# A change to a kernel

A Trainium2 kernel in raw Bass. Each change is traced through the code before it is run; then its result is given, and at the end why.

## The inputs

From the reference program:

~~~python
kernel_name = 'mk_decoder_preln_d1_seqx_r8_0d26a7'
~~~

The reference program's inputs, by name, type and shape:

~~~text
x: float32 [4, 256, 256]
ctx_1024: float32 [4, 256, 128]
L0_attn_q_w: float32 [256, 256]
L0_attn_q_b: float32 [256]
L0_attn_k_w: float32 [256, 256]
L0_attn_k_b: float32 [256]
L0_attn_v_w: float32 [256, 256]
L0_attn_v_b: float32 [256]
L0_attn_o_w: float32 [256, 256]
L0_attn_o_b: float32 [256]
L0_xattn_Wq: float32 [128, 128]
L0_xattn_bq: float32 [128]
L0_xattn_Wk: float32 [128, 128]
L0_xattn_bk: float32 [128]
L0_ffn_W1: float32 [1024, 256]
L0_ffn_W2: float32 [256, 1024]
L0_ffn_W3: float32 [1024, 256]
~~~

## The kernel

This version passes the check below. Parts that the changes do not touch are left out, as marked.

~~~python
# ... lines 1 to 8 stand in the diff
    TOK, D = x.shape
    T = TOK // P
    B = 4
    S = TOK // B
    G, TG = 2, T // 2
    N = TG * P
    K = D // P
    HD = 16
    HC = P // HD
    H = w1T.shape[1]
    J = H // P
    LN_EPS, Z_EPS = 1e-5, 1e-6
    RSQRT_SEED = 0x5F3759DF
# ... lines 22 to 24 left out
    ctx = ExitStack()
    with ctx:
        def sb(name, shape, dt=f32):
            return ctx.enter_context(nc.sbuf_tensor(name, shape, dt))
        def sem(name):
            return ctx.enter_context(nc.semaphore(name))
        res = sb("res", [P, T, D])
        ln = sb("ln", [P, T, D])
# ... lines 33 to 37 left out
        kvs = sb("kvs", [P, T, 2 * K, KVW])
        ctx_sb = sb("ctx_sb", [P, TOK])
        ek = ctx_sb[:, :].rearrange("p (t c) -> p t c", c=D)
        wqkv = [sb("wqkv_hi", [P, K, 3 * D], f32r), sb("wqkv_lo", [P, K, 3 * D], f32r)]
        wqkv_raw = kvs[:, :, :, :].rearrange("p t c w -> p (t c w)")[:, 0:K * 3 * D].rearrange(
            "p (k n) -> p k n", k=K)
        wo = sb("wo", [P, K, D])
        wxq = sb("wxq", [P, 2, P])
        xqk = sb("xqk", [P, B, 2, S])
        att = xqk
        attT = sb("attT", [P, B, K, S])
        w13_raw = sb("w13_raw", [P, 2, H])
        w13 = [sb("w13_hi", [P, 2, K, H], f32r), sb("w13_lo", [P, 2, K, H], f32r)]
        w2a = sb("w2a", [P, J, D])
        w2b = sb("w2b", [P, J, D])
        w2s = [sb("w2s_hi", [P, 2, D], f32r), sb("w2s_lo", [P, 2, D], f32r)]
        w2 = [sb("w2_hi", [P, J, D], f32r), sb("w2_lo", [P, J, D], f32r)]
        kvx = sb("kvx", [P, B, K, P + HC])
# ... lines 56 to 77 stand in the diff
        zs = sb("zs", [P, K, HC])
        rz = sb("rz", [P, K, HC])
        bank = [ctx.enter_context(nc.psum_tensor(f"bank{i}", [P, 512], f32)) for i in range(8)]
        ring_at = {"wide": 0, "up": 0, "late": 0}
        RINGS = {"wide": (0, 1, 2, 3, 4, 5, 6, 7), "up": (0, 1, 2), "late": (3, 4, 5)}
        ACC = (6, 7)
        where = {}
        before = {}
        last_in = [None] * 8
        def place(unit, ring):
            b = RINGS[ring][ring_at[ring] % len(RINGS[ring])] if isinstance(ring, str) else ring
# ... lines 89 to 101 stand in the diff
        xqk_done = sem("xqk_done")
        max_done = sem("max_done")
        exp_done = sem("exp_done")
        att_done = sem("att_done")
# ... lines 106 to 114 left out
        attn_done = sem("attn_done")
        aT_done = sem("aT_done")
        xob_done = sem("xob_done")
        x1_done = sem("x1_done")
        x2_done = sem("x2_done")
        ready = sem("ready")
        wqkv_hi = sem("wqkv_hi_done")
        wqkv_lo = sem("wqkv_lo_done")
# ... lines 123 to 129 left out
        silu_done = sem("silu_done")
        hid_done = sem("hid_done")
        hid_hi = sem("hid_hi_done")
        hid_lo = sem("hid_lo_done")
        out_done = sem("out_done")
        stored = sem("stored")
        def emptied(unit):
            kind, n = unit
# ... lines 138 to 151 stand in the diff
            for j in range(J):
                place(("gate", g * J + j), "up")
# ... lines 154 to 160 stand in the diff
        def _(sp):
            def load(name, dst, src):
                sp.dma_start(dst, src).then_inc(loaded[name], 16)
# ... lines 164 to 172 stand in the diff
                for k in range(K):
                    n = 2 * i + k
                    if n >= 2:
                        sp.wait_ge(w13_lo, n - 1)
                        sp.wait_ge(w13_hi, n - 1)
                    load(f"{m}{k}", w13_raw[:, n % 2, :], w[k * P:(k + 1) * P, :])
            ot = tiles(out)
            for n in range(2 * G):
                sp.wait_ge(out_done, n + 1)
                sp.dma_start(ot[:, 2 * n:2 * n + 2, :], res[:, 2 * n:2 * n + 2, :]).then_inc(stored, 16)
# ... lines 183 to 195 stand in the diff
                nc.gpsimd.tensor_tensor(half, half, ob[:, :].unsqueeze(1).to_broadcast([P, TG, D]),
                                        ALU.add).then_inc(xob_done, 1)
            residual_bias(0)
            pool.wait_ge(loaded["w2"], 16)
            src, dst = w2a, w2b
            for s, step in enumerate((1, 2, 4)):
# ... lines 202 to 205 left out
                nc.gpsimd.tensor_tensor(o[:, :, 0, :], a[:, :, 0, :], a[:, :, 1, :], ALU.add).then_inc(fly, 1)
# ... lines 207 to 209 left out
                    residual_bias(1)
            for n in range(4):
                pool.wait_ge(w2s_hi, n + 1)
                if n:
# ... lines 214 to 221 stand in the diff
                                                w13[0][:, m // 2, m % 2, :], ALU.subtract).then_inc(w13_lo, 1)
            for i in range(G * J):
                pool.wait_ge(hid_done, i + 1)
                pool.wait_ge(hid_hi, i + 1)
                if i >= 3:
                    pool.wait_ge(mm["down"], i - 2)
                nc.gpsimd.tensor_tensor(hs[1][:, i % 3, :], hid[:, i % 2, :], hs[0][:, i % 3, :],
                                        ALU.subtract).then_inc(hid_lo, 1)
        @block.scalar
# ... lines 231 to 258 stand in the diff
                                     ACT.Identity, bias=xqb[:, which:which + 1]).then_inc(xqk_done, 1)
            def softmax_exp(b):
                act.wait_ge(max_done, b + 1)
                for i in range(2):
                    last = nc.scalar.activation(att[:, b, i, :], bank[where["energy", b]][:, i * S:(i + 1) * S],
                                                ACT.Exp, bias=nmx[:, b, i:i + 1], accum_out=sums[:, b, i:i + 1])
                last.then_inc(exp_done, 1)
            def turn_hi(layer, n):
                act.wait_ge(mm[f"lnT{layer}"], n + 1)
                copy(lnT[0][:, n // 2, n % 2, :], bank[where[f"lnT{layer}", n]][:, :], turned_hi[layer])
# ... lines 269 to 274 stand in the diff
            def turn_att(b):
                act.wait_ge(mm["attT"], b + 1)
                copy(attT[:, b, :, :].rearrange("p k s -> p (k s)"), bank[where["attT", b]][:, :], attT_done)
# ... lines 278 to 284 stand in the diff
                g, m = n // 2, n % 2
                src = bank[where["q", n]][:, :]
                nc.scalar.activation(eq[:, m, :], src, ACT.Relu, scale=-1.0, bias=qbn[:, m:m + 1]).then_inc(q_clamped, 1)
                nc.scalar.activation(qp[:, g, m, :], src, ACT.Identity, bias=qb1[:, m:m + 1])
                act.wait_ge(q_clamped, n + 1)
                nc.scalar.activation(eq[:, m, :], eq[:, m, :], ACT.Exp, scale=-1.0).then_inc(q_exp, 1)
            def k_part(t):
                act.wait_ge(kv_done, t + 1)
                if t >= TG:
                    act.wait_ge(k_done, t - TG + 1)
                e = ek[:, t % TG, :]
                nc.scalar.activation(e.rearrange("p (k c) -> p k c", k=K), kvs[:, t, 0:K, 0:P],
                                     ACT.Relu, scale=-1.0, bias=one[:, 0:1]).then_inc(k_clamped, 1)
                act.wait_ge(k_clamped, t + 1)
                nc.scalar.activation(e, e, ACT.Exp, scale=-1.0).then_inc(k_exp, 1)
            def split_w13(m):
                act.wait_ge(loaded[("w10", "w11", "w30", "w31")[m]], 16)
                copy(w13[0][:, m // 2, m % 2, :], w13_raw[:, m % 2, :], w13_hi)
            def split_w2(n):
                act.wait_ge(fly, 6)
                if n:
                    act.wait_ge(mm["w2h"], n)
                    act.wait_ge(w2s_lo, n)
                copy(w2s[0][:, :, :], w2b[:, 2 * n:2 * n + 2, :], w2s_hi)
            def turned_w2(n):
                act.wait_ge(mm["w2h"], n + 1)
                nc.scalar.activation(w2[0][:, 2 * n:2 * n + 2, :].rearrange("p j d -> p (j d)"),
                                     bank[where["w2h", n]][:, :], ACT.Copy, scale=HAD_SCALE).then_inc(w2_hi, 1)
            def silu(i):
                act.wait_ge(mm["gate"], i + 1)
                if i >= 2:
                    act.wait_ge(hid_done, i - 1)
                nc.scalar.activation(gated[:, i % 2, :], bank[where["gate", i]][:, :], ACT.Silu).then_inc(silu_done, 1)
            def hidden_hi(i):
                act.wait_ge(hid_done, i + 1)
# ... lines 320 to 376 stand in the diff
        def _(dve):
            links = [0]
            def link(ins):
                links[0] += 1
# ... lines 381 to 420 stand in the diff
                nc.vector.tensor_tensor(lnT[1][:, n // 2, n % 2, :], bank[where[f"lnT{layer}", n]][:, :],
                                        lnT[0][:, n // 2, n % 2, :].bitcast(f32),
                                        ALU.subtract).then_inc(turned_lo[layer], 1)
            def row_max(b):
                dve.wait_ge(mm["energy"], b + 1)
                nc.vector.reduce_max(nmx[:, b, :], bank[where["energy", b]][:, :].rearrange("p (i s) -> p i s", i=2),
                                     AX.X, negate=True).then_inc(max_done, 1)
            def softmax_norm(b):
                dve.wait_ge(exp_done, b + 1)
                link(nc.vector.reciprocal(rsum[:, b, :], sums[:, b, :]))
                settle()
                for i in range(2):
                    last = nc.vector.tensor_scalar(att[:, b, i, :], att[:, b, i, :], rsum[:, b, i:i + 1], None, ALU.mult)
                last.then_inc(att_done, 1)
# ... lines 435 to 438 left out
            def kv_bias(t):
                dve.wait_ge(mm["kv"], t + 1)
                nc.vector.tensor_tensor(kvs[:, t, :, 0:P], bank[where["kv", t]][:, :].rearrange("p (c w) -> p c w", w=P),
                                        kvb[:, :].rearrange("p (c w) -> p c w", w=P), ALU.add).then_inc(kv_done, 1)
            def k_elu(t):
                dve.wait_ge(k_exp, t + 1)
                k1 = kvs[:, t, 0:K, 0:P]
                nc.vector.tensor_tensor(k1, ek[:, t % TG, :].rearrange("p (k c) -> p k c", k=K), k1,
                                        ALU.max).then_inc(k_done, 1)
            def kv_blocks(b):
                dve.wait_ge(mm["kvm"], b + 1)
                src = bank[where["kvm", b]][:, 0:K * KVW].rearrange("p (k w) -> p k w", k=K)
                nc.vector.tensor_tensor(kvx[:, b, :, 0:P], src[:, :, 0:P],
                                        headmask.unsqueeze(1).to_broadcast([P, K, P]), ALU.mult)
                nc.vector.tensor_tensor(kvx[:, b, :, P:P + HC], src[:, :, P:P + 1].to_broadcast([P, K, HC]),
                                        headcols.unsqueeze(1).to_broadcast([P, K, HC]), ALU.mult).then_inc(kvx_done, 1)
            def attn_rows(t):
                dve.wait_ge(mm["attn"], t + 1)
                src = bank[where["attn", t]][:, 0:K * (P + HC)].rearrange("p (k w) -> p k w", k=K)
                link(nc.vector.tensor_scalar(zs[:, :, :], src[:, :, P:P + HC], Z_EPS, None, ALU.add))
                settle()
                link(nc.vector.reciprocal(rz[:, :, :], zs[:, :, :]))
                settle()
                nc.vector.tensor_tensor(ln[:, t, :].rearrange("p (k h e) -> p k h e", k=K, h=HC),
                                        src[:, :, 0:P].rearrange("p k (h e) -> p k h e", h=HC),
                                        rz[:, :, :].unsqueeze(3).to_broadcast([P, K, HC, HD]),
                                        ALU.mult).then_inc(attn_done, 1)
            def add_residual(kind, n, done):
                dve.wait_ge(mm[kind], n + 1)
                two = res[:, 2 * n:2 * n + 2, :].rearrange("p t c -> p (t c)")
                nc.vector.tensor_tensor(two, bank[where[kind, n]][:, :], two, ALU.add).then_inc(done, 1)
            def w2_low(n):
                dve.wait_ge(w2_hi, n + 1)
                dve.wait_ge(mm["w2h"], n + 1)
                nc.vector.scalar_tensor_tensor(out=w2[1][:, 2 * n:2 * n + 2, :].rearrange("p j d -> p (j d)"),
                                               in0=bank[where["w2h", n]][:, :], scalar=HAD_SCALE,
                                               in1=w2[0][:, 2 * n:2 * n + 2, :].rearrange("p j d -> p (j d)").bitcast(f32),
                                               op0=ALU.mult, op1=ALU.subtract).then_inc(w2_lo, 1)
            def hidden(i):
                dve.wait_ge(silu_done, i + 1)
                dve.wait_ge(mm["lin"], i + 1)
# ... lines 480 to 482 left out
                nc.vector.tensor_tensor(hid[:, i % 2, :], bank[where["lin", i]][:, :], gated[:, i % 2, :],
                                        ALU.mult).then_inc(hid_done, 1)
            def output(n):
# ... lines 486 to 530 stand in the diff
                    k_elu(t - 1)
            k_elu(T - 1)
# ... lines 533 to 564 stand in the diff
                    output(0)
                    output(1)
            output(2)
            output(3)
        @block.tensor
        def _(pe):
            def claim(*unit):
                if before[unit] is not None:
                    pe.wait_ge(*emptied(before[unit]))
                return bank[where[unit]]
            def cross_projection(n):
                h, which = n // 2, n % 2
# ... lines 577 to 585 stand in the diff
                ps = claim("energy", b)
                pe.wait_ge(xqk_done, 2 * (b // 2) + 2)
                for i in range(2):
# ... lines 589 to 603 stand in the diff
                ps = claim("attT", b)
                pe.wait_ge(att_done, b + 1)
                for k in range(K):
                    for i in range(2):
                        last = nc.tensor.transpose(ps[:, k * S + i * P:k * S + (i + 1) * P],
                                                   att[:, b, i, k * P:(k + 1) * P], ident)
                last.then_inc(mm["attT"], 1)
            def query(n):
# ... lines 612 to 615 left out
                pe.wait_ge(wqkv_lo, 1)
                for i, (wp, xp) in enumerate(PARTS):
                    for k in range(K):
                        last = nc.tensor.matmul(ps[:, :], wqkv[wp][:, k, m * P:(m + 1) * P], lnT[xp][:, g, k, :],
                                                start=(i == 0 and k == 0), stop=(i == 2 and k == K - 1))
                last.then_inc(mm["q"], 1)
# ... lines 622 to 628 stand in the diff
                                                start=(i == 0 and k == 0), stop=(i == 2 and k == K - 1))
                last.then_inc(mm["kv"], 1)
            def key_times_value(b):
                ps = claim("kvm", b)
# ... lines 633 to 637 left out
                last.then_inc(mm["kvm"], 1)
            def attention(t):
                g, r = t // TG, t % TG
                ps = claim("attn", t)
                pe.wait_ge(q_done, 2 * g + 2)
                pe.wait_ge(kvx_done, t // 2 + 1)
                W = P + HC
# ... lines 645 to 647 left out
                last.then_inc(mm["attn"], 1)
            def rows_times(stage, n, weights):
                ps = claim(stage, n)
                for i in range(2):
                    t = 2 * (n % 2) + i
                    for k in range(K):
                        last = nc.tensor.matmul(ps[:, i * D:(i + 1) * D], colT[:, n // 2, k, t * P:(t + 1) * P],
                                                weights(k), start=(k == 0), stop=(k == K - 1))
                last.then_inc(mm[stage], 1)
            def project(g):
                pe.wait_ge(aT_done, 2 * g + 2)
                pe.wait_ge(loaded["ow"], 16)
                for n in (2 * g, 2 * g + 1):
                    rows_times("o", n, lambda k: wo[:, k, :])
            def cross(g):
                pe.wait_ge(turned2, 2 * g + 2)
                pe.wait_ge(attT_done, 2 * g + 2)
                for n in (2 * g, 2 * g + 1):
# ... lines 666 to 672 stand in the diff
                    last = nc.tensor.matmul(ps[:, :], had_r[:, :], w2s[part][:, :, :].rearrange("p j d -> p (j d)"),
                                            start=(part == 1), stop=(part == 0))
                last.then_inc(mm["w2h"], 1)
            def up(i):
# ... lines 677 to 683 left out
                for which, stage in enumerate(("gate", "lin")):
                    ps = claim(stage, i)
                    for n, (wp, xp) in enumerate(PARTS):
# ... lines 687 to 690 left out
                    last.then_inc(mm[stage], 1)
            def down(i):
                g, j = i // J, i % J
                if j == 0:
                    for n in range(2):
                        claim("acc", 2 * g + n)
# ... lines 697 to 700 left out
                for t in range(TG):
                    ps = bank[ACC[t // 2]][:, (t % 2) * D:(t % 2 + 1) * D]
                    for n, (wp, xp) in enumerate(PARTS):
                        last = nc.tensor.matmul(ps, hs[xp][:, i % 3, t * P:(t + 1) * P], w2[wp][:, j, :],
# ... lines 705 to 722 stand in the diff
            key_times_value(1)
            query(2)
            query(3)
            for t in range(TG):
# ... lines 727 to 757 stand in the diff
            down(G * J - 1)
def kernel(**inputs):
    import numpy as np
    import concourse.bacc as bacc
    from concourse.bass_utils import run_bass_kernel_spmd
    P, HD, D = 128, 16, 256
    ones = np.ones((1, 1), np.float32)
    had = ones
# ... lines 766 to 786 stand in the diff
    aps = [nc.dram_tensor(n, v.shape, mybir.dt.float32, kind="ExternalInput").ap() for n, v in arrays.items()]
    out = nc.dram_tensor("out", (a["x"].size // D, D), mybir.dt.float32, kind="ExternalOutput").ap()
    decoder_layer(nc, *aps, out)
    r = run_bass_kernel_spmd(nc, [arrays], core_ids=[0])
    return r.results[0]["out"].reshape(a["x"].shape)
~~~

## The check

Each version is built for the chip and then run in the instruction-level simulator with its race detector on. The run must end, and the outputs must be finite and agree with the reference within bounds. A version can fail by a data race, a semaphore race, a deadlock, NaN or inf, wrong values, a read of memory that it has not written, or a refusal by the build. The simulator fills memory that was never written with NaN and refuses most reads of bytes that still belong to an earlier tile.

## Change 1, to the kernel above

~~~diff
--- before.py
+++ after.py
@@ -1,8 +1,7 @@
 import concourse.bass as bass
 from concourse import mybir
 from contextlib import ExitStack
-def decoder_layer(nc, x, ctxT, q_wT, k_wT, v_wT, o_wT, xq_wT, xk_wT, w1T, w3T, w2T,
-                  q_b, xq_b, xk_b, k_b, v_b, o_b, consts, out):
+def decoder_layer(nc, x, ctxT, q_wT, kv_wT, o_wT, xqk_wT, w1T, w3T, w2T, row_bias, cols, out):
     f32, f32r, i32 = mybir.dt.float32, mybir.dt.float32r, mybir.dt.int32
     ALU, ACT, AX = mybir.AluOpType, mybir.ActivationFunctionType, mybir.AxisListType
     P = 128
@@ -56,22 +55,22 @@
         gated = qp[:, 0, :, :]
         hid = qp[:, 1, :, :]
         hs = [sb("hid_hi", [P, 3, N], f32r), sb("hid_lo", [P, 3, N], f32r)]
-        kvb = sb("kvb", [P, 2 * D])
-        ob = sb("ob", [P, D])
-        qb = sb("qb", [P, K])
+        rowb = sb("rowb", [P, 3 * D])
+        kvb, ob = rowb[:, 0:2 * D], rowb[:, 2 * D:3 * D]
         qb1 = sb("qb1", [P, K])
-        xqb = sb("xqb", [P, 2])
-        cst = sb("cst", [P, 2 * P + P + HC])
+        cst = sb("cst", [P, 3 * P + HC + K + 2])
         ident, had, headmask = cst[:, 0:P], cst[:, P:2 * P], cst[:, 2 * P:3 * P]
         headcols = cst[:, 3 * P:3 * P + HC]
+        qb, xqb = cst[:, 3 * P + HC:3 * P + HC + K], cst[:, 3 * P + HC + K:3 * P + HC + K + 2]
         had_r = sb("had_r", [P, P], f32r)
         qbn = sb("qbn", [P, K])
         one = sb("one", [P, 1])
         stats = sb("stats", [P, TG, 6])
-        mv = sb("mv", [P, TG, 2])
+        mv = sb("mv", [P, 3, T, 2])
         ve = sb("ve", [P, TG])
         nt = sb("nt", [P, TG])
-        rstd = sb("rstd", [P, TG])
+        rstd = sb("rstd", [P, 3, T])
+        shift2 = sb("shift2", [P, T])
         nmx = sb("nmx", [P, B, 2])
         sums = sb("sums", [P, B, 2])
         rsum = sb("rsum", [P, B, 2])
@@ -89,13 +88,14 @@
             if isinstance(ring, str):
                 ring_at[ring] += 1
             where[unit], before[unit], last_in[b] = b, last_in[b], unit
-        DMA_NAMES = ("x0", "x1", "consts", "ctx", "wxq", "wxk", "qw", "kw", "vw", "w2", "ow", "w10", "w11",
-                     "w30", "w31", "qb", "xqb", "xkb", "kb", "vb", "ob")
+        DMA_NAMES = ("x0", "x1", "cols", "ctx", "wxqk", "qw", "kvw", "w2", "ow", "w10", "w11", "w30", "w31", "rowb")
         loaded = {n: sem("loaded_" + n) for n in DMA_NAMES}
         mm = {n: sem("mm_" + n) for n in ("xqk", "lnT0", "lnT1", "lnT2", "energy", "q", "kv", "kvm", "attn",
                                           "aT", "attT", "o", "xm", "w2h", "gate", "lin", "down")}
         chain = sem("dve_chain")
-        normed = [sem(f"normed{i}") for i in range(3)]
+        normed = {0: sem("ln1_rows"), 2: sem("ln3_rows")}
+        scale2 = sem("ln2_scale")
+        shifted2 = sem("ln2_shifted")
         turned_hi = {0: sem("ln1T_hi"), 2: sem("ln3T_hi")}
         turned_lo = {0: sem("ln1T_lo"), 2: sem("ln3T_lo")}
         turned2 = sem("ln2T")
@@ -138,14 +138,16 @@
             return {"xqk": xqk_done, "lnT0": turned_lo[0], "lnT1": turned2, "lnT2": turned_lo[2],
                     "energy": exp_done, "q": q_exp, "kv": kv_done, "kvm": kvx_done, "attn": attn_done,
                     "aT": aT_done, "attT": attT_done, "o": x1_done, "xm": x2_done, "w2h": w2_lo,
-                    "gate": silu_done, "lin": hid_done, "acc": out_done}[kind], n + 1
-        EARLY = ([("xqk", i) for i in range(4)] + [("lnT0", 0), ("lnT0", 1), ("energy", 0), ("energy", 1),
-                 ("q", 0), ("q", 1)] + [("kv", i) for i in range(4)] + [("energy", 2), ("energy", 3)]
-                 + [("lnT0", 2), ("lnT0", 3), ("attT", 0), ("attT", 1), ("kvm", 0), ("kvm", 1), ("q", 2), ("q", 3)]
+                    "gate": silu_done, "lin": hid_done, "acc": out_done}[kind], 2 * n + 2 if kind == "xm" else n + 1
+        EARLY = ([("xqk", 0), ("xqk", 1), ("lnT0", 0), ("lnT0", 1), ("xqk", 2), ("xqk", 3)]
+                 + [("energy", i) for i in range(4)]
+                 + [("lnT0", 2), ("lnT0", 3), ("q", 0), ("q", 1)] + [("kv", i) for i in range(4)]
+                 + [("attT", 0), ("attT", 1), ("kvm", 0), ("kvm", 1), ("q", 2), ("q", 3)]
                  + [("attn", i) for i in range(4)] + [("kv", i) for i in range(4, 8)] + [("aT", 0), ("aT", 1)]
-                 + [("attT", 2), ("attT", 3), ("o", 0), ("o", 1), ("kvm", 2), ("kvm", 3)]
-                 + [("attn", i) for i in range(4, 8)] + [("lnT1", 0), ("lnT1", 1), ("w2h", 0), ("w2h", 1), ("aT", 2), ("aT", 3)]
-                 + [("xm", 0), ("xm", 1), ("o", 2), ("o", 3), ("w2h", 2), ("w2h", 3), ("lnT2", 0), ("lnT2", 1)])
+                 + [("attT", 2), ("attT", 3), ("o", 0), ("o", 1), ("kvm", 2), ("kvm", 3), ("lnT1", 0), ("lnT1", 1)]
+                 + [("attn", i) for i in range(4, 8)] + [("xm", 0), ("xm", 1), ("aT", 2), ("aT", 3)]
+                 + [("w2h", i) for i in range(4)] + [("o", 2), ("o", 3), ("lnT2", 0), ("lnT2", 1),
+                 ("lnT1", 2), ("lnT1", 3)])
         for unit in EARLY:
             place(unit, "wide")
         for g in range(G):
@@ -154,7 +156,7 @@
                 place(("lin", g * J + j), "up")
             for i in range(2):
                 place(("acc", 2 * g + i), ACC[i])
-        for unit in (("lnT1", 2), ("lnT1", 3), ("xm", 2), ("xm", 3), ("lnT2", 2), ("lnT2", 3)):
+        for unit in (("xm", 2), ("xm", 3), ("lnT2", 2), ("lnT2", 3)):
             place(unit, "late")
         block = ctx.enter_context(nc.Block())
         @block.sync
@@ -164,9 +166,8 @@
             xt = tiles(x)
             load("x0", res[:, 0:TG, :], xt[:, 0:TG, :])
             load("qw", wqkv_raw[:, :, 0:D], q_wT.rearrange("(k p) n -> p k n", p=P))
-            load("kw", wqkv_raw[:, :, D:2 * D], k_wT.rearrange("(k p) n -> p k n", p=P))
-            load("vw", wqkv_raw[:, :, 2 * D:3 * D], v_wT.rearrange("(k p) n -> p k n", p=P))
             load("x1", res[:, TG:T, :], xt[:, TG:T, :])
+            load("kvw", wqkv_raw[:, :, D:3 * D], kv_wT.rearrange("(k p) n -> p k n", p=P))
             load("w2", w2a[:, :, :], w2T.rearrange("(j p) d -> p j d", p=P))
             load("ow", wo[:, :, :], o_wT.rearrange("(k p) n -> p k n", p=P))
             for i, (m, w) in enumerate((("w1", w1T), ("w3", w3T))):
@@ -183,13 +184,12 @@
             sp.wait_ge(stored, 2 * G * 16)
         @block.gpsimd
         def _(pool):
-            for i, n in enumerate(("qw", "kw", "vw")):
+            for i, (n, s) in enumerate((("qw", slice(0, D)), ("kvw", slice(D, 3 * D)))):
                 pool.wait_ge(loaded[n], 16)
                 pool.wait_ge(wqkv_hi, i + 1)
-                s = slice(i * D, (i + 1) * D)
                 nc.gpsimd.tensor_tensor(wqkv[1][:, :, s], wqkv_raw[:, :, s], wqkv[0][:, :, s],
                                         ALU.subtract).then_inc(wqkv_lo, 1)
-            pool.wait_ge(loaded["ob"], 16)
+            pool.wait_ge(loaded["rowb"], 16)
             def residual_bias(g):
                 pool.wait_ge(normed[0], TG * (g + 1))
                 half = res[:, g * TG:(g + 1) * TG, :]
@@ -214,8 +214,8 @@
                     pool.wait_ge(mm["w2h"], n)
                 nc.gpsimd.tensor_tensor(w2s[1][:, :, :], w2b[:, 2 * n:2 * n + 2, :], w2s[0][:, :, :],
                                         ALU.subtract).then_inc(w2s_lo, 1)
-                if n in (0, 2):
-                    for m in (n, n + 1):
+                if n in (1, 3):
+                    for m in (n - 1, n):
                         pool.wait_ge(loaded[("w10", "w11", "w30", "w31")[m]], 16)
                         pool.wait_ge(w13_hi, m + 1)
                         nc.gpsimd.tensor_tensor(w13[1][:, m // 2, m % 2, :], w13_raw[:, m % 2, :],
@@ -231,28 +231,20 @@
         def _(act):
             def load(name, dst, src):
                 act.dma_start(dst, src).then_inc(loaded[name], 16)
+            load("wxqk", wxq[:, :, :], xqk_wT.rearrange("c (w d) -> c w d", w=2))
             load("ctx", ctx_sb[:, :], ctxT)
-            load("wxq", wxq[:, 0, :], xq_wT)
-            load("wxk", wxq[:, 1, :], xk_wT)
-            load("xqb", xqb[:, 0:1], xq_b)
-            load("xkb", xqb[:, 1:2], xk_b)
-            load("consts", cst[:, :], consts)
-            load("qb", qb[:, :], q_b)
-            load("kb", kvb[:, 0:D], k_b.partition_broadcast(P))
-            load("vb", kvb[:, D:2 * D], v_b.partition_broadcast(P))
-            load("ob", ob[:, :], o_b.partition_broadcast(P))
+            load("cols", cst[:, :], cols)
+            load("rowb", rowb[:, :], row_bias.partition_broadcast(P))
             def copy(dst, src, done):
                 nc.scalar.activation(dst, src, ACT.Copy).then_inc(done, 1)
-            def split_qkv():
-                for i, n in enumerate(("qw", "kw", "vw")):
-                    act.wait_ge(loaded[n], 16)
-                    s = slice(i * D, (i + 1) * D)
-                    copy(wqkv[0][:, :, s], wqkv_raw[:, :, s], wqkv_hi)
+            def split_qkv(i):
+                n, part = (("qw", slice(0, D)), ("kvw", slice(D, 3 * D)))[i]
+                act.wait_ge(loaded[n], 16)
+                copy(wqkv[0][:, :, part], wqkv_raw[:, :, part], wqkv_hi)
             def cross_projection(n):
                 act.wait_ge(mm["xqk"], n + 1)
                 if n == 0:
-                    act.wait_ge(loaded["xqb"], 16)
-                    act.wait_ge(loaded["xkb"], 16)
+                    act.wait_ge(loaded["cols"], 16)
                 h, which = n // 2, n % 2
                 nc.scalar.activation(xqk[:, 2 * h:2 * h + 2, which, :],
                                      bank[where["xqk", n]][:, :].rearrange("p (b s) -> p b s", b=2),
@@ -269,6 +261,11 @@
             def turn_2(n):
                 act.wait_ge(mm["lnT1"], n + 1)
                 copy(colT[:, n // 2, n % 2, :], bank[where["lnT1", n]][:, :], turned2)
+            def shift_rows(g):
+                act.wait_ge(scale2, g + 1)
+                for t in range(g * TG, (g + 1) * TG):
+                    nc.scalar.activation(ln[:, t, :], res[:, t, :], ACT.Identity,
+                                         bias=shift2[:, t:t + 1]).then_inc(shifted2, 1)
             def turn_attn(n):
                 act.wait_ge(mm["aT"], n + 1)
                 copy(colT[:, n // 2, n % 2, :], bank[where["aT", n]][:, :], aT_done)
@@ -278,7 +275,6 @@
             def q_parts(n):
                 act.wait_ge(mm["q"], n + 1)
                 if n == 0:
-                    act.wait_ge(loaded["qb"], 16)
                     act.wait_ge(ready, 1)
                 if n >= 2:
                     act.wait_ge(q_done, n - 1)
@@ -320,57 +316,60 @@
                 if i >= 3:
                     act.wait_ge(mm["down"], i - 2)
                 copy(hs[0][:, i % 3, :], hid[:, i % 2, :], hid_hi)
-            act.wait_ge(ready, 1)
-            split_qkv()
-            for n in range(4):
-                cross_projection(n)
+            split_qkv(0)
+            cross_projection(0)
+            cross_projection(1)
             turn_hi(0, 0)
             turn_hi(0, 1)
+            cross_projection(2)
+            cross_projection(3)
+            split_qkv(1)
+            turn_hi(0, 2)
+            turn_hi(0, 3)
             softmax_exp(0)
             softmax_exp(1)
             q_parts(0)
             q_parts(1)
+            softmax_exp(2)
+            softmax_exp(3)
             for t in range(TG):
                 k_part(t)
-            turn_hi(0, 2)
-            turn_hi(0, 3)
-            softmax_exp(2)
-            softmax_exp(3)
             turn_att(0)
             turn_att(1)
             q_parts(2)
             q_parts(3)
             split_w13(0)
             split_w13(1)
+            turn_attn(0)
+            turn_attn(1)
             for t in range(TG, T):
                 k_part(t)
-            turn_attn(0)
-            turn_attn(1)
             turn_att(2)
             turn_att(3)
-            split_w2(0)
             turn_2(0)
             turn_2(1)
+            shift_rows(0)
+            split_w2(0)
+            turn_attn(2)
+            turn_attn(3)
             turned_w2(0)
             split_w2(1)
             turned_w2(1)
             split_w2(2)
-            turn_attn(2)
-            turn_attn(3)
-            split_w13(2)
-            split_w13(3)
             turned_w2(2)
             split_w2(3)
             turned_w2(3)
+            split_w13(2)
+            split_w13(3)
             turn_hi(2, 0)
             turn_hi(2, 1)
+            turn_2(2)
+            turn_2(3)
+            shift_rows(1)
             for i in range(G * J):
                 silu(i)
                 hidden_hi(i)
-                if i == 1:
-                    turn_2(2)
-                    turn_2(3)
-                if i == 5:
+                if i == 4:
                     turn_hi(2, 2)
                     turn_hi(2, 3)
         @block.vector
@@ -381,40 +380,56 @@
                 ins.then_inc(chain, 1)
             def settle():
                 dve.wait_ge(chain, links[0])
-            def layernorm(layer, g):
-                t0 = g * TG
-                for t in range(TG):
-                    if layer == 0 and t == 0:
+            def row_scales(layer, g):
+                own = slice(g * TG, (g + 1) * TG)
+                for t in range(g * TG, (g + 1) * TG):
+                    if layer == 0 and t % TG == 0:
                         dve.wait_ge(loaded[f"x{g}"], 16)
                     if layer == 1 and t % 2 == 0:
-                        dve.wait_ge(x1_done, 2 * g + t // 2 + 1)
-                    if layer == 2 and t % 2 == 0:
-                        dve.wait_ge(x2_done, 2 * g + t // 2 + 1)
-                    link(nc.vector.bn_stats(stats[:, t, :], res[:, t0 + t, :]))
+                        dve.wait_ge(x1_done, t // 2 + 1)
+                    if layer == 2:
+                        dve.wait_ge(x2_done, t + 1)
+                    link(nc.vector.bn_stats(stats[:, t % TG, :], res[:, t, :]))
                 settle()
-                for t in range(TG):
-                    link(nc.vector.bn_aggr(mv[:, t, :], stats[:, t, :]))
+                for t in range(g * TG, (g + 1) * TG):
+                    link(nc.vector.bn_aggr(mv[:, layer, t, :], stats[:, t % TG, :]))
                 settle()
-                link(nc.vector.tensor_scalar(ve[:, :], mv[:, :, 1], LN_EPS, None, ALU.add))
+                link(nc.vector.tensor_scalar(ve[:, :], mv[:, layer, own, 1], LN_EPS, None, ALU.add))
                 settle()
+                y = rstd[:, layer, own]
                 link(nc.vector.tensor_scalar(nt[:, :].bitcast(i32), ve[:, :].bitcast(i32), 1, None,
                                              ALU.logical_shift_right))
                 settle()
-                link(nc.vector.tensor_scalar(rstd[:, :].bitcast(i32), nt[:, :].bitcast(i32), -1, RSQRT_SEED,
+                link(nc.vector.tensor_scalar(y.bitcast(i32), nt[:, :].bitcast(i32), -1, RSQRT_SEED,
                                              ALU.mult, ALU.add))
                 settle()
                 for _ in range(3):
-                    link(nc.vector.tensor_tensor(nt[:, :], rstd[:, :], rstd[:, :], ALU.mult))
+                    link(nc.vector.tensor_tensor(nt[:, :], y, y, ALU.mult))
                     settle()
                     link(nc.vector.scalar_tensor_tensor(out=nt[:, :], in0=nt[:, :], scalar=-0.5, in1=ve[:, :],
                                                         op0=ALU.mult, op1=ALU.mult))
                     settle()
-                    link(nc.vector.scalar_tensor_tensor(out=rstd[:, :], in0=nt[:, :], scalar=1.5, in1=rstd[:, :],
+                    link(nc.vector.scalar_tensor_tensor(out=y, in0=nt[:, :], scalar=1.5, in1=y,
                                                         op0=ALU.add, op1=ALU.mult))
                     settle()
-                for t in range(TG):
-                    nc.vector.tensor_scalar(ln[:, t0 + t, :], res[:, t0 + t, :], mv[:, t, 0:1], rstd[:, t:t + 1],
+            def layernorm(layer, g):
+                row_scales(layer, g)
+                for t in range(g * TG, (g + 1) * TG):
+                    nc.vector.tensor_scalar(ln[:, t, :], res[:, t, :], mv[:, layer, t, 0:1], rstd[:, layer, t:t + 1],
                                             ALU.subtract, ALU.mult).then_inc(normed[layer], 1)
+            def scale_2(g):
+                row_scales(1, g)
+                own = slice(g * TG, (g + 1) * TG)
+                nc.vector.scalar_tensor_tensor(out=shift2[:, own], in0=mv[:, 1, own, 0], scalar=-1.0,
+                                               in1=rstd[:, 1, own], op0=ALU.mult, op1=ALU.mult).then_inc(scale2, 1)
+            def add_cross(n):
+                dve.wait_ge(mm["xm"], n + 1)
+                for i in range(2):
+                    t = 2 * n + i
+                    dve.wait_ge(shifted2, t + 1)
+                    nc.vector.scalar_tensor_tensor(out=res[:, t, :], in0=bank[where["xm", n]][:, i * D:(i + 1) * D],
+                                                   scalar=rstd[:, 1, t:t + 1], in1=ln[:, t, :],
+                                                   op0=ALU.mult, op1=ALU.add).then_inc(x2_done, 1)
             def turn_lo(layer, n):
                 dve.wait_ge(turned_hi[layer], n + 1)
                 dve.wait_ge(mm[f"lnT{layer}"], n + 1)
@@ -486,45 +501,43 @@
                 dve.wait_ge(mm["down"], J * (n // 2 + 1))
                 two = res[:, 2 * n:2 * n + 2, :].rearrange("p t c -> p (t c)")
                 nc.vector.tensor_tensor(two, bank[where["acc", n]][:, :], two, ALU.add).then_inc(out_done, 1)
-            dve.wait_ge(loaded["qb"], 16)
+            layernorm(0, 0)
+            dve.wait_ge(loaded["cols"], 16)
             link(nc.vector.memset(one[:, :], 1.0))
-            link(nc.vector.tensor_scalar(qbn[:, :], qb[:, :], -1.0, None, ALU.mult))
-            nc.vector.tensor_scalar(qb1[:, :], qb[:, :], 1.0, None, ALU.add).then_inc(ready, 1)
-            layernorm(0, 0)
-            dve.wait_ge(loaded["consts"], 16)
-            nc.vector.tensor_copy(had_r[:, :], had).then_inc(ready, 1)
-            dve.wait_ge(loaded["kb"], 16)
-            dve.wait_ge(loaded["vb"], 16)
+            link(nc.vector.tensor_copy(had_r[:, :], had))
+            link(nc.vector.tensor_scalar(qbn[:, :], qb, -1.0, None, ALU.mult))
+            nc.vector.tensor_scalar(qb1[:, :], qb, 1.0, None, ALU.add).then_inc(ready, 1)
+            dve.wait_ge(loaded["rowb"], 16)
             link(nc.vector.tensor_scalar(kvb[:, 0:D], kvb[:, 0:D], 1.0, None, ALU.add))
-            settle()
+            layernorm(0, 1)
             turn_lo(0, 0)
             turn_lo(0, 1)
             row_max(0)
             row_max(1)
-            softmax_norm(0)
-            softmax_norm(1)
+            turn_lo(0, 2)
+            turn_lo(0, 3)
+            row_max(2)
+            row_max(3)
             q_elu(0)
             q_elu(1)
-            dve.wait_ge(wqkv_lo, 3)
+            dve.wait_ge(wqkv_lo, 2)
             link(nc.vector.memset(kvs[:, :, K:2 * K, P:P + 1], 1.0))
+            settle()
             for t in range(TG):
                 kv_bias(t)
                 if t:
                     k_elu(t - 1)
             k_elu(TG - 1)
-            layernorm(0, 1)
-            turn_lo(0, 2)
-            turn_lo(0, 3)
-            row_max(2)
-            row_max(3)
+            softmax_norm(0)
+            softmax_norm(1)
             kv_blocks(0)
             kv_blocks(1)
             softmax_norm(2)
             softmax_norm(3)
+            for t in range(TG):
+                attn_rows(t)
             q_elu(2)
             q_elu(3)
-            for t in range(TG):
-                attn_rows(t)
             for t in range(TG, T):
                 kv_bias(t)
                 if t > TG:
@@ -533,32 +546,30 @@
             dve.wait_ge(xob_done, 1)
             add_residual("o", 0, x1_done)
             add_residual("o", 1, x1_done)
-            layernorm(1, 0)
             kv_blocks(2)
             kv_blocks(3)
+            scale_2(0)
             for t in range(TG, T):
                 attn_rows(t)
-            w2_low(0)
-            w2_low(1)
-            add_residual("xm", 0, x2_done)
-            add_residual("xm", 1, x2_done)
+            add_cross(0)
+            add_cross(1)
             layernorm(2, 0)
+            for n in range(4):
+                w2_low(n)
             dve.wait_ge(xob_done, 2)
             add_residual("o", 2, x1_done)
             add_residual("o", 3, x1_done)
-            w2_low(2)
-            w2_low(3)
             turn_lo(2, 0)
             turn_lo(2, 1)
-            layernorm(1, 1)
+            scale_2(1)
             for i in range(G * J):
                 hidden(i)
+                if i == 1:
+                    add_cross(2)
+                    add_cross(3)
                 if i == 2:
-                    add_residual("xm", 2, x2_done)
-                    add_residual("xm", 3, x2_done)
-                if i == 3:
                     layernorm(2, 1)
-                if i == 5:
+                if i == 4:
                     turn_lo(2, 2)
                     turn_lo(2, 3)
                 if i == J + 1:
@@ -577,9 +588,7 @@
                 ps = claim("xqk", n)
                 if n == 0:
                     pe.wait_ge(loaded["ctx"], 16)
-                    pe.wait_ge(loaded["wxq"], 16)
-                if n == 1:
-                    pe.wait_ge(loaded["wxk"], 16)
+                    pe.wait_ge(loaded["wxqk"], 16)
                 nc.tensor.matmul(ps[:, :], wxq[:, which, :], ctx_sb[:, h * N:(h + 1) * N],
                                  start=True, stop=True).then_inc(mm["xqk"], 1)
             def energy(b):
@@ -589,15 +598,15 @@
                     last = nc.tensor.matmul(ps[:, i * S:(i + 1) * S], xqk[:, b, 0, i * P:(i + 1) * P], xqk[:, b, 1, :],
                                             start=True, stop=True)
                 last.then_inc(mm["energy"], 1)
-            def turn_rows(stage, g, rows_done):
+            def turn_rows(stage, g, rows, rows_done, tiles_a_count=1):
                 pair = [claim(stage, 2 * g + c) for c in range(K)]
                 if stage == "lnT0" and g == 0:
-                    pe.wait_ge(loaded["consts"], 16)
+                    pe.wait_ge(loaded["cols"], 16)
                 for t in range(TG):
-                    pe.wait_ge(rows_done, g * TG + t + 1)
+                    pe.wait_ge(rows_done, (g * TG + t) // tiles_a_count + 1)
                     for c in range(K):
                         last = nc.tensor.transpose(pair[c][:, t * P:(t + 1) * P],
-                                                   ln[:, g * TG + t, c * P:(c + 1) * P], ident)
+                                                   rows[:, g * TG + t, c * P:(c + 1) * P], ident)
                         if t == TG - 1:
                             last.then_inc(mm[stage], 1)
             def turn_att(b):
@@ -622,7 +631,7 @@
             def key_value(t):
                 g, r = t // TG, t % TG
                 ps = claim("kv", t)
-                pe.wait_ge(wqkv_lo, 3)
+                pe.wait_ge(wqkv_lo, 2)
                 for i, (wp, xp) in enumerate(PARTS):
                     for k in range(K):
                         last = nc.tensor.matmul(ps[:, :], lnT[xp][:, g, k, r * P:(r + 1) * P], wqkv[wp][:, k, D:3 * D],
@@ -666,7 +675,7 @@
                     rows_times("xm", n, lambda k: attT[:, n, k, :])
             def hadamard(n):
                 ps = claim("w2h", n)
-                pe.wait_ge(ready, 2)
+                pe.wait_ge(ready, 1)
                 pe.wait_ge(w2s_hi, n + 1)
                 pe.wait_ge(w2s_lo, n + 1)
                 for part in (1, 0):
@@ -705,18 +714,18 @@
                                                 start=(j == 0 and n == 0 and t % 2 == 0),
                                                 stop=(j == J - 1 and n == 2 and t % 2 == 1), skip_group_check=True)
                 last.then_inc(mm["down"], 1)
-            for n in range(4):
-                cross_projection(n)
-            turn_rows("lnT0", 0, normed[0])
-            energy(0)
-            energy(1)
+            cross_projection(0)
+            cross_projection(1)
+            turn_rows("lnT0", 0, ln, normed[0])
+            cross_projection(2)
+            cross_projection(3)
+            for b in range(B):
+                energy(b)
+            turn_rows("lnT0", 1, ln, normed[0])
             query(0)
             query(1)
             for t in range(TG):
                 key_value(t)
-            energy(2)
-            energy(3)
-            turn_rows("lnT0", 1, normed[0])
             turn_att(0)
             turn_att(1)
             key_times_value(0)
@@ -727,31 +736,28 @@
                 attention(t)
             for t in range(TG, T):
                 key_value(t)
-            turn_rows("aT", 0, attn_done)
+            turn_rows("aT", 0, ln, attn_done)
             turn_att(2)
             turn_att(3)
             project(0)
             key_times_value(2)
             key_times_value(3)
+            turn_rows("lnT1", 0, res, x1_done, 2)
             for t in range(TG, T):
                 attention(t)
-            turn_rows("lnT1", 0, normed[1])
-            hadamard(0)
-            hadamard(1)
-            turn_rows("aT", 1, attn_done)
             cross(0)
+            turn_rows("aT", 1, ln, attn_done)
+            for n in range(4):
+                hadamard(n)
             project(1)
-            hadamard(2)
-            hadamard(3)
-            turn_rows("lnT2", 0, normed[2])
+            turn_rows("lnT2", 0, ln, normed[2])
+            turn_rows("lnT1", 1, res, x1_done, 2)
             for i in range(G * J):
                 up(i)
-                if i == 1:
-                    turn_rows("lnT1", 1, normed[1])
-                if i == 2:
+                if i == 0:
                     cross(1)
-                if i == 5:
-                    turn_rows("lnT2", 1, normed[2])
+                if i == 4:
+                    turn_rows("lnT2", 1, ln, normed[2])
                 if i >= 2:
                     down(i - 2)
             down(G * J - 2)
@@ -766,21 +772,22 @@
     while had.shape[0] < P:
         had = np.block([[had, had], [had, -had]])
     heads = np.arange(P) // HD
-    consts = np.concatenate([
+    a = {n: np.asarray(v) for n, v in inputs.items()}
+    cols = np.concatenate([
         np.eye(P, dtype=np.float32), had.astype(np.float32),
         (heads[:, None] == heads[None, :]).astype(np.float32),
-        (heads[:, None] == np.arange(P // HD)[None, :]).astype(np.float32)], axis=1)
-    a = {n: np.asarray(v) for n, v in inputs.items()}
+        (heads[:, None] == np.arange(P // HD)[None, :]).astype(np.float32),
+        a["L0_attn_q_b"].reshape(-1, P).T, a["L0_xattn_bq"].reshape(P, 1), a["L0_xattn_bk"].reshape(P, 1)], axis=1)
     arrays = {
         "x": a["x"].reshape(-1, D),
         "ctxT": a["ctx_1024"].reshape(-1, P).T,
-        "q_wT": a["L0_attn_q_w"].T, "k_wT": a["L0_attn_k_w"].T, "v_wT": a["L0_attn_v_w"].T, "o_wT": a["L0_attn_o_w"].T,
-        "xq_wT": a["L0_xattn_Wq"].T, "xk_wT": a["L0_xattn_Wk"].T,
+        "q_wT": a["L0_attn_q_w"].T,
+        "kv_wT": np.concatenate([a["L0_attn_k_w"].T, a["L0_attn_v_w"].T], axis=1),
+        "o_wT": a["L0_attn_o_w"].T,
+        "xqk_wT": np.concatenate([a["L0_xattn_Wq"].T, a["L0_xattn_Wk"].T], axis=1),
         "w1T": a["L0_ffn_W1"].T, "w3T": a["L0_ffn_W3"].T, "w2T": a["L0_ffn_W2"].T,
-        "q_b": a["L0_attn_q_b"].reshape(-1, P).T,
-        "xq_b": a["L0_xattn_bq"].reshape(P, 1), "xk_b": a["L0_xattn_bk"].reshape(P, 1),
-        "k_b": a["L0_attn_k_b"], "v_b": a["L0_attn_v_b"], "o_b": a["L0_attn_o_b"],
-        "consts": consts,
+        "row_bias": np.concatenate([a["L0_attn_k_b"], a["L0_attn_v_b"], a["L0_attn_o_b"]]),
+        "cols": cols,
     }
     arrays = {n: np.ascontiguousarray(v) for n, v in arrays.items()}
     nc = bacc.Bacc("TRN2", target_bir_lowering=False, num_devices=1)
~~~

### Trace

1. The hunks, in order.
- Signature: merged weights and biases.
- SBUF: `rowb`, a wider `cst` (3·128+8+2+2 = 396 columns), `mv`/`rstd` per layer, `shift2`.
- Semaphores: fewer `loaded`; `normed` keeps 0 and 2; new `scale2`, `shifted2`.
- `emptied`: "xm" threshold 2n+2. EARLY is reordered and lnT1 2,3 join it.
- SP, pool and act loads and splits: two qkv parts. Pool's w13 low split moves to n = 1, 3.
- Act: `shift_rows`, new order.
- DVE: `row_scales`, `scale_2`, `add_cross`, new order.
- PE: `turn_rows` takes rows and a divisor; new order.
- Host: concatenations.

2. Host layouts. `cols` is 128+128+128+8+2+1+1 = 396 columns, equal to `cst`. `qb` takes columns 392:394 and `xqb` 394:396, in host order. `xqk_wT` is [c, 256], split "(w d)" into q then k. ctxT rows number 128, so c = 128. `row_bias` is k, v, o, matching `kvb, ob`. `kvb[:, :]` on an AP slice is legal. `kvw` fills D:3D as k|v. These agree.

3. Do the two-part splits order correctly? Act does `split_qkv(0)` then `split_qkv(1)`, so `wqkv_hi` reaches 1, then 2. Pool waits i+1 and increments `wqkv_lo`. Query waits lo ≥ 1, key_value lo ≥ 2. DVE waits lo ≥ 2 before the memset into `kvs`, which aliases `wqkv_raw`: pool at 2 means both raw parts have been read, and pool waited for act. That closes the alias.

4. `kvb` +1 is linked, then `layernorm(0,1)` runs settle many times, and a further `settle()` precedes kv_bias. The v memset in `kvs` column P is settled too. Closed. `one`, `had_r` and `qbn` are linked but `ready` sits only on `qb1`: act reads `qbn` and `one` after ready ≥ 1, PE reads `had_r` after ready ≥ 1. Formerly `one` and `qbn` were already covered by the `ready` on `qb1`, the last op of the same DVE FIFO; now `had_r` uses the same form. DVE finishes each op before the next drains past it, so the later increment follows. The old `had_r` copy carried its own increment; this form is of the kind accepted for `qbn`.

5. Act start: the old `ready` wait went. `cross_projection(0)` waits `loaded["cols"]`, covering `xqb`. `q_parts(0)` keeps `ready`. k_part follows it on act. Closed.

6. Does `ek` (aliasing `ctx_sb`) overwrite live ctx? k_part(0) waits kv_done 1, from kv mm, which PE issues after all xqk matmuls; act itself has waited mm xqk 4. Closed.

7. Bank map, wide ring of 8, by index in EARLY: xqk0:0, xqk1:1, lnT0 0,1: 2,3, xqk2,3: 4,5, energy0-3: 6,7,0,1, lnT0 2,3: 2,3, q0,1: 4,5, kv0-3: 6,7,0,1, attT0,1: 2,3, kvm0,1: 4,5, q2,3: 6,7, attn0-3: 0-3, kv4-7: 4-7, aT0,1: 0,1, attT2,3: 2,3, o0,1: 4,5, kvm2,3: 6,7, lnT1 0,1: 0,1, attn4-7: 2-5, xm0,1: 6,7, aT2,3: 0,1, w2h0-3: 2-5, o2,3: 6,7, lnT2 0,1: 0,1, lnT1 2,3: 2,3. PE's issue order matches: each claim waits the predecessor's consumer.

8. Is the predecessor's reader count in order? aT0 on bank 0 waits attn_done 1, and so on. o2 on bank 6 claims after xm0: x2_done ≥ 2. o3 after xm1: x2_done ≥ 4. `add_cross` increments once per tile, so 2n+2 fits. lnT0 waits only turned_lo, whose DVE op waited turned_hi. Energy waits exp_done, which follows max_done. q uses q_exp; on act the Identity read of the bank precedes that exp in FIFO with an intervening wait. Closed.

9. Late ring: up units use banks 0,1,2. gate0 on bank 0 claims after lnT2 0 (turned_lo[2] ≥ 1), lin0 on bank 1 after lnT2 1, gate1 on bank 2 after lnT1 2 (turned2 ≥ 3). Late: xm2 bank 3 after lnT1 3 (turned2 ≥ 4), xm3 bank 4 after w2h2, lnT2 2 bank 5 after w2h3, lnT2 3 bank 3 after xm2: x2_done ≥ 6. acc on 6,7 after o2,o3: x1_done 3,4. Closed.

10. Cycle search around the middle. PE: kv4-7, aT0 (attn_done), attT2,3, project(0), kvm2,3, lnT1 0 (x1_done 1,2), attn4-7, cross(0), aT1, hadamards, project(1). DVE: attn_rows 0-3, q_elu 2,3, kv 4-7 with k_elu, o residuals, kv_blocks 2,3, scale_2(0), attn_rows 4-7, add_cross, layernorm(2,0), w2_low.
- Act: turn_attn 0,1 precede k_part 4-7; PE's aT0 needs attn_done 4 and claims banks 0,1, free after attn. PE reaches aT0 after key_value 4-7, whose claims are kvm0,1 and q2,3: met. Act waits on turn_attn only delay k_part(4); DVE kv_bias(4) needs PE alone. No cycle.
- kvm2 claims bank 6 after kv6 (kv_done 7): DVE reaches it through k_elu(5), act k_part(5). k_part(4) waits k_done 1. Closed.
- lnT1 claims aT0's bank: aT_done, act already did it.
- Act order then turn_att 2,3, turn_2, shift_rows(0) waiting scale2 1. DVE's scale_2(0) needs x1_done only and kvx. Closed.

11. `shift_rows(0)` writes `ln[:, 0:4]`. Earlier readers: PE turn aT0 of `ln` 0-3; act's turn_attn waited mm aT 1 and 2, each on the last transpose of its column, and PE completes in order. Writer attn_rows (DVE) precedes through that chain. Act's `res` read waits scale2 1, which follows x1. Then add_cross writes `res` after shifted2 ≥ t+1, and PE's lnT1 read of `res` precedes xm through turned2. Does layernorm(2,0) overwrite `ln` while add_cross reads it? Same DVE engine: row_scales waits x2_done, closing it. `rstd`, `shift2`: scale_2 ends settled before `shift2`; add_cross reads `rstd` after that.

12. Is `mv` safe? bn_aggr settles; layer-wise slots mean no reuse. `stats` is reused across groups on DVE with bn_aggr settled. `nt` and `ve` likewise.

13. Math: LN2 xm is attention over transposed rows. `cross` multiplies `colT` (rows turned) by attT per row, so scaling a row commutes, and the centring remains to be checked: xm(res)·rstd against xm(ln). With ln = (res−mean)·rstd, ln·A = rstd·(res·A − mean·rowsum). att is softmax normalised over its free axis, and attT's contraction index k was the source column of `att`, so the sum over k of att[i, k] is 1. Hence rstd·(res·A) − mean·rstd. `add_cross` gives rstd·xm + (res + shift2), shift2 = −mean·rstd. This agrees with `res + xm(ln)`.

14. colT precision: turn_2 copies res rather than ln, into the same buffer. colT group 0 is written by turn_2 0, read by cross(0), while turn_attn 0 data must have been read by project(0): turn_2 waits mm lnT1, after project on PE. turn_attn(2) and turn_2(2) write group 1: lnT1 1 follows project(1). Closed.

15. Second half. Act: split_w2(0), turn_attn 2,3, turned_w2(0)... turned_w2(3), split_w13(2),(3). Pool: n = 0 low, n = 1 low, then w13 low m = 0,1, n = 2 low, n = 3 low, then m = 2,3 needing w13_hi 3,4. Act's split_w2(1) waits mm w2h 1 and w2s_lo 1; split_w2(2) waits w2s_lo 2; no cycle, as act's w13 2,3 come after. The SP refill waits w13_lo 1: pool gives it after n = 1. Pool's n = 1 step needs w2s_hi 2, but hadamards come after aT1, fine. w2h2 claims bank 4 after attn6: done. PE hadamards precede project(1), whose o2 waits x2_done 2 from DVE before w2_low. DVE w2_low(n) needs w2_hi n+1, while PE hadamards claim only attn units: no cycle. Act waits for turned_w2 only on PE.

16. lnT2 0 (PE after project(1)) waits normed[2] 1-4, done by DVE early. layernorm(2,0) writes `ln` 0-3. Its claim waits aT_done 3,4: act. lnT1 1 claims banks 2,3 after w2h0,1: w2_lo. Rows wait (4+t)//2+1 = 3,3,4,4. DVE x1 2,3 comes before turn_lo(2): no cycle. Act's turn_hi(2), turn_2(2), then shift_rows(1) waits scale2 2; DVE's scale_2(1) follows turn_lo(2,0..1). up(0) then cross(1) waits turned2 4, attT_done 4. DVE add_cross(2) after hidden(1) needs xm, PE after up(0). Is hidden(1) blocked? gate1 claims turned2 3: met. PE lnT2 1 at i = 4 claims x2_done 6; layernorm(2,1) at DVE i = 2. up(2..4) need hid_done of earlier items, reached. Act turn_hi(2,2) after silu(4). turn_lo after hidden(4). up(8) follows. Closed.

17. `xob_done`: residual_bias(1) on pool writes `res` 4-7 after normed[0] 8, now issued early. The riskiest access is `shift_rows` rewriting `ln` under the PE transposes; turn_attn's waits on `mm["aT"]` close it. No fault found; the unmarked risk is `had_r` under a later op's increment (step 4). The forecast is a pass.

Verdict before the run: it passes the check (chance of passing: 77 in 100).

### Result

The version passed the check.

## Why change 1 passed

A near version deadlocked:

~~~text
DeadlockException: Deadlock detected!
simulate(): machine quiescent with 22 timeline(s) still parked — deadlock:
  core 0 I-113: parked on SemWait { wait: SyncWait { sync_type: semaphore, id: 162, ant_name: Some("w13_hi_done"), wait_mode: sem_ge_imm, wait_value: Some(3), wait_reg: None }, receive_overhead_ns: 35 }
  core 0 I-1297: parked on SemWait { wait: SyncWait { sync_type: semaphore, id: 166, ant_name: Some("w2s_lo_done"), wait_mode: sem_ge_imm, wait_value: Some(4), wait_reg: None }, receive_overhead_ns: 29 }
[cut]
~~~

From that version to this one (the hunks that bear on the fault; 5 others are left out):

~~~diff
--- before.py
+++ after.py
@@ -214,6 +215,6 @@
                 nc.gpsimd.tensor_tensor(w2s[1][:, :, :], w2b[:, 2 * n:2 * n + 2, :], w2s[0][:, :, :],
                                         ALU.subtract).then_inc(w2s_lo, 1)
-                if n in (0, 2):
-                    for m in (n, n + 1):
+                if n in (1, 3):
+                    for m in (n - 1, n):
                         pool.wait_ge(loaded[("w10", "w11", "w30", "w31")[m]], 16)
                         pool.wait_ge(w13_hi, m + 1)
@@ -359,11 +360,11 @@
             split_w2(3)
             turned_w2(3)
-            turn_2(2)
-            turn_2(3)
-            shift_rows(1)
             split_w13(2)
             split_w13(3)
             turn_hi(2, 0)
             turn_hi(2, 1)
+            turn_2(2)
+            turn_2(3)
+            shift_rows(1)
             for i in range(G * J):
                 silu(i)
@@ -554,13 +555,11 @@
             add_cross(1)
             layernorm(2, 0)
-            w2_low(0)
-            w2_low(1)
-            turn_lo(2, 0)
-            turn_lo(2, 1)
+            for n in range(4):
+                w2_low(n)
             dve.wait_ge(xob_done, 2)
             add_residual("o", 2, x1_done)
             add_residual("o", 3, x1_done)
-            w2_low(2)
-            w2_low(3)
+            turn_lo(2, 0)
+            turn_lo(2, 1)
             scale_2(1)
             for i in range(G * J):
~~~

The riskiest spot is a three-queue loop over w2 and w13. Act issues `split_w13(2)` only after `turned_w2(3)`, which waits for `mm["w2h"]` 4. PE's `hadamard(3)` gives that after `pe.wait_ge(w2s_lo, n + 1)`, value 4. So Pool must post its fourth `w2s_lo` before waiting for `w13_hi` 3. Now `if n in (1, 3):` with `for m in (n - 1, n):` does so: at n = 3 the subtract comes first.

In the near version `if n in (0, 2):` made Pool wait for `w13_hi` 3 at n = 2, before the fourth subtract. The message shows both ends: I-113 waiting for `w13_hi_done` 3 (likely Pool) and I-1297 for `w2s_lo_done` 4 (likely PE's `hadamard(3)`). The kernel before the change kept the old condition safely because act ran `split_w13(2)` before `turned_w2(2)`.

The near code holds a second cycle, hidden by the first and not run alone. DVE's `turn_lo(2, 0)` preceded `add_residual("o", 2, x1_done)`; act's `turn_hi(2, 0)` followed `turn_2(2)`, whose lnT1 transposes need `x1_done` 3. This version reverses both orders.

The deciding rule comes from the code: each queue runs in issue order, so a wait must not stand before the increment its own producer needs.

The trace in hindsight. The forecast was right. Step 15 decided it: it lists "n = 3 low, then m = 2,3 needing w13_hi 3,4" and sees act's w13 parts come after. Step 16 closes the second cycle with "x1 2,3 comes before turn_lo(2)".

Step 10 is false in "DVE reaches it through k_elu(5)": `kv_bias(6)` comes before `k_elu(5)`; only `k_elu(4)` of that group precedes it.

Step 4 is false in "DVE finishes each op before the next drains past it": the Trainium skill's VectorE page says a next op that is not held starts earlier, and that the DRAIN is no data-visibility fence. The simulator accepts the `had_r` ordering.

Step 17's "now issued early" holds for `normed[0]` 8, since the diff moves `layernorm(0, 1)` up on DVE; Pool's condition for `residual_bias(1)` is in left-out lines.

To carry over. When work is reordered across queues, follow each moved wait back to its producer and check that nothing the producer needs is issued behind that wait, as with `w13_hi` and `w2s_lo` on Pool. After one cycle is found, check the other moved pairs too, since one deadlock can hide another.
